# A change to a kernel

A Trainium2 kernel in raw Bass. Each change is traced through the code before it is run; then its result is given, and at the end why.

## The inputs

From the reference program:

~~~python
kernel_name = 'mk_xattn_seq_d2_seqx_r8_81db83'
~~~

The reference program's inputs, by name, type and shape:

~~~text
x: float32 [64, 64, 256]
ctx_2048: float32 [64, 64, 256]
mask_1x1xSxS2_fc1: float32 [1, 1, 64, 64]
mask_Bx1xSxS2_ff1: float32 [64, 1, 64, 64]
L0_xattn_ln1_s: float32 [256]
L0_xattn_ln1_b: float32 [256]
L0_xattn_w_qkv: float32 [256, 768]
L0_xattn_b_qkv: float32 [768]
L0_xattn_w_ao: float32 [256, 256]
L0_xattn_b_ao: float32 [256]
L0_xattn_ln2_s: float32 [256]
L0_xattn_ln2_b: float32 [256]
L0_xattn_w_q: float32 [256, 256]
L0_xattn_b_q: float32 [256]
L0_xattn_w_kv: float32 [256, 512]
L0_xattn_b_kv: float32 [512]
L0_xattn_w_co: float32 [256, 256]
L0_xattn_b_co: float32 [256]
L0_xattn_ln3_s: float32 [256]
L0_xattn_ln3_b: float32 [256]
L0_xattn_w1: float32 [256, 1024]
L0_xattn_b1: float32 [1024]
L0_xattn_w2: float32 [1024, 256]
L0_xattn_b2: float32 [256]
L1_xattn_ln1_w: float32 [256]
L1_xattn_ln1_b: float32 [256]
L1_xattn_ln2_w: float32 [256]
L1_xattn_ln2_b: float32 [256]
L1_xattn_maa_x: float32 [256]
L1_xattn_maa_w1: float32 [256, 160]
L1_xattn_maa_w2: float32 [5, 32, 256]
L1_xattn_maa_stack: float32 [1, 5, 256]
L1_xattn_time_decay: float32 [256]
L1_xattn_td_w1: float32 [256, 64]
L1_xattn_td_w2: float32 [64, 256]
L1_xattn_u: float32 [32, 8, 1]
L1_xattn_Wr: float32 [256, 256]
L1_xattn_Wk: float32 [256, 256]
L1_xattn_Wv: float32 [256, 256]
L1_xattn_Wg: float32 [256, 256]
L1_xattn_Wo: float32 [256, 256]
L1_xattn_gn_w: float32 [256]
L1_xattn_gn_b: float32 [256]
L1_xattn_ffn_maa_k: float32 [256]
L1_xattn_ffn_maa_r: float32 [256]
L1_xattn_Wfk: float32 [256, 256]
L1_xattn_Wfr: float32 [256, 256]
L1_xattn_Wfv: float32 [256, 256]
~~~

## The kernel

This version passes the check below. Parts that the changes do not touch are left out, as marked.

~~~python
import concourse.bass as bass
from concourse import mybir
from contextlib import ExitStack
import numpy as np
FP32 = mybir.dt.float32
ALU = mybir.AluOpType
ACT = mybir.ActivationFunctionType
AX = mybir.AxisListType
B, S, C = 64, 64, 256
P = 128
HALVES = C // P
TILES = B * S // P
# ... lines 13 to 20 left out
RH, RS = 32, 8
HPH = RH // HALVES
DM, DD, NMIX = 32, 64, 5
COLS = {}
for _name, _n in (("ln1_s", 2), ("ln1_b", 2), ("b_q_self", 2), ("b_k_self", 2), ("b_v_self", 2),
                  ("ln2_s", 2), ("ln2_b", 2), ("b_q_cross", 2), ("b_k_cross", 2), ("b_v_cross", 2),
                  ("ln3_s", 2), ("ln3_b", 2), ("b1", 8), ("r_ln1_w", 2), ("r_ln1_b", 2),
                  ("r_ln2_w", 2), ("r_ln2_b", 2), ("maa_x", 2), ("maa_stack", 2 * NMIX),
# ... lines 29 to 34 left out
def later(n):
    return not isinstance(n, int) or n > 0
# ... lines 37 to 138 left out
def attention_phase(core, cross):
# ... lines 140 to 147 left out
    with ExitStack() as ctx:
# ... lines 149 to 160 left out
        heads = sb("heads", [P, C])
# ... lines 162 to 164 left out
        tr, qk, vv, proj = (core.banks[i] for i in (0, 1, 2, 7))
        tr, trh = tr[:, 0:C], tr[:, C:2 * C]
# ... lines 167 to 214 left out
        def _(pe):
            def transpose_in(t):
# ... lines 217 to 221 left out
                for half in range(HALVES):
                    last = nc.tensor.transpose(tr[:, half * P:(half + 1) * P], xn[:, half * P:(half + 1) * P],
# ... lines 224 to 275 left out
            def transpose_heads(t):
# ... lines 277 to 279 left out
                for half in range(HALVES):
                    last = nc.tensor.transpose(trh[:, half * P:(half + 1) * P], heads[:, half * P:(half + 1) * P],
# ... lines 282 to 322 left out
        def _(act):
# ... lines 324 to 328 left out
            def copy_ln(t):
# ... lines 330 to 334 left out
                for half in range(HALVES):
                    last = nc.scalar.activation(lnT[:, half, :], tr[:, half * P:(half + 1) * P], ACT.Identity,
# ... lines 337 to 372 left out
            def exps(t):
# ... lines 374 to 376 left out
                nc.scalar.activation(probs[:, :], z[:, :, :].rearrange("p h k -> p (h k)"),
                                     ACT.Exp).then_inc(probs_ready, 1)
# ... lines 379 to 431 left out
        def _(dve):
# ... lines 433 to 449 left out
            def divide(t):
# ... lines 451 to 459 left out
                for b in range(BPT):
                    rows = slice(b * S, (b + 1) * S)
                    last = nc.vector.tensor_tensor(
                        heads[rows, :].rearrange("p (r e d) -> p r e d", e=2, d=HD),
# ... lines 464 to 488 left out
def gelu_phase(core):
# ... lines 490 to 493 left out
    with ExitStack() as ctx:
# ... lines 495 to 499 left out
        tr = core.banks[0:2]
# ... lines 501 to 514 left out
        def _(pe):
            def transpose(s):
                pe.wait_ge(xn_ready, s + 1)
                if later(s):
                    pe.wait_ge(ln_ready, s)
                for half in range(HALVES):
                    for j in range(n4):
                        last = nc.tensor.transpose(tr[half][:, j * P:(j + 1) * P],
                                                   xn[:, j, half * P:(half + 1) * P], core.ident[:, :])
                last.then_inc(xnT_ready, 1)
# ... lines 525 to 555 left out
        def _(act):
            def copy_in(s):
                act.wait_ge(xnT_ready, s + 1)
                for half in range(HALVES):
                    last = nc.scalar.activation(lnT[:, half, :], tr[half], ACT.Identity,
                                                scale=col(core, "ln3_s", half), bias=col(core, "ln3_b", half))
                last.then_inc(ln_ready, 1)
# ... lines 563 to 569 left out
            copy_in(0)
            gelus(0)
            copy_in(1)
            with act.Fori(1, runs - 1) as s:
                gelus(s)
                copy_in(s + 1)
# ... lines 576 to 596 left out
                for j in range(n4):
                    t = s * n4 + j
                    dve.wait_ge(x_ready, t + 1)
                    nc.vector.bn_stats(core.stats[:, ds(t, 6)], core.x[:, ds(t, C)])
            normalise(0)
            normalise(1)
            add_residual(0)
            with dve.Fori(1, runs - 1) as s:
                normalise(s + 1)
                add_residual(s)
            add_residual(runs - 1)
MIX = (1, 0, 3, 2, 4)
NW, NK, NR, NV, NG = range(NMIX)
CH = 2
RT = CH * P
RB = RT // S
RUNS = B * S // RT
JG = 2
GROUPS_R = HALVES * RS // JG
def recurrence_phase(core):
    nc = core.nc
    w = core.w
    with ExitStack() as ctx:
        def sb(name, shape):
            return ctx.enter_context(nc.sbuf_tensor(f"rec_{name}", shape, FP32))
        xn = sb("xn", [P, CH, C])
        xa = sb("xa", [P, HALVES, RB, S + 1])
        sx = sb("sx", [P, HALVES, RB, S])
        xin = sb("xin", [P, HALVES, RT])
        mixer_a, mixer_b = sb("mixer_a", [P, RT]), sb("mixer_b", [DM, RT])
        mixed = sb("mixed", [P, 2, HALVES, RT])
        xm = sb("xm", [P, 2, HALVES, RT])
        decay_in = sb("decay_in", [DD, RT])
        decay_exp = sb("decay_exp", [P, HALVES * RB, S])
        gate_tanh = sb("gate_tanh", [P, HALVES * RT])
        kT = sb("kT", [P, 2, HALVES, RB, S])
        rT = sb("rT", [P, 2, HALVES, RT])
        vT = sb("vT", [P, 2, HALVES, RT])
        wT = sb("wT", [P, 2, HALVES * RB, S])
        bonus = sb("bonus", [P, HALVES, RT])
        v_tok = sb("v_tok", [P, CH * C])
        bonus_sum = sb("bonus_sum", [P, CH * RH])
        st = sb("st", [P, GROUPS_R, JG, RB, S])
        o = sb("o", [P, CH * C])
        o_sq = sb("o_sq", [P, CH * C])
        mean = sb("mean", [P, CH * RH])
        tr, small = core.banks[0], core.banks[1]
        mix_banks, proj_banks = core.banks[2:4], core.banks[4:6]
        v_bank, o_bank = core.banks[6], core.banks[7]
        names = ("xn_ready xnT_ready xa_ready first_slot sx_ready xin_ready mixer_ready mixer_tanh mix_ready mixed_ready "
                 "xm_ready decay_ready decay_tanh proj_ready copied gate_ready gate_done decay_expd w_ready v_tok_ready v_tok_copied "
                 "bonus_ready bonus_sum_ready bonus_sum_copied vj_ready kv_ready slot_ready scanned read_ready summed "
                 "o_bonus o_ready mean_ready mean_scaled o_stored sq_ready var_stored").split()
        sem = dict(zip(names, semaphores(nc, ctx, *(f"rec_{n}" for n in names))))
        (xn_ready, xnT_ready, xa_ready, first_slot, sx_ready, xin_ready, mixer_ready, mixer_tanh, mix_ready, mixed_ready,
         xm_ready, decay_ready, decay_tanh, proj_ready, copied, gate_ready, gate_done, decay_expd, w_ready, v_tok_ready, v_tok_copied,
         bonus_ready, bonus_sum_ready, bonus_sum_copied, vj_ready, kv_ready, slot_ready, scanned, read_ready, summed,
         o_bonus, o_ready, mean_ready, mean_scaled, o_stored, sq_ready, var_stored) = (sem[n] for n in names)
        block = ctx.enter_context(nc.Block())
        def bodies(eng, body):
            body(0, 0, True, True)
            body(1, 1, True, True)
            with eng.Fori(1, RUNS // 2 - 1) as i:
                body(2 * i, 0, True, True)
                body(2 * i + 1, 1, True, True)
            body(RUNS - 2, 0, True, False)
            body(RUNS - 1, 1, False, False)
        @block.gpsimd
        def _(pool):
            with pool.Fori(0, RUNS) as s:
                for m in range(NMIX):
                    pool.wait_ge(mixed_ready, s * NMIX + m + 1)
                    if m >= 2:
                        pool.wait_ge(proj_ready, s * NMIX + m - 1)
                    nc.gpsimd.tensor_tensor(
                        xm[:, m % 2, :, :].rearrange("p h (b t) -> p (h b) t", t=S),
                        mixed[:, m % 2, :, :].rearrange("p h (b t) -> p (h b) t", t=S),
                        xa[:, :, :, 1:S + 1].rearrange("p h b t -> p (h b) t"), ALU.add).then_inc(xm_ready, 1)
        @block.tensor
        def _(pe):
            def transpose(s):
# ... lines 678 to 683 stand in the diff
                        last = nc.tensor.transpose(tr[:, a:a + P], xn[:, c, half * P:(half + 1) * P], core.ident[:, :])
                last.then_inc(xnT_ready, 1)
            def mixer(s):
                pe.wait_ge(xin_ready, s + 1)
                if later(s):
                    pe.wait_ge(v_tok_copied, s)
                for kb in range(HALVES):
                    nc.tensor.matmul(small[:, 0:RT], w["maa_w1"][:, kb, 0:P], xin[:, kb, :],
                                     start=(kb == 0), stop=(kb == HALVES - 1))
                for kb in range(HALVES):
                    last = nc.tensor.matmul(small[0:DM, RT:2 * RT], w["maa_w1"][:, kb, P:P + DM], xin[:, kb, :],
                                            start=(kb == 0), stop=(kb == HALVES - 1))
                last.then_inc(mixer_ready, 1)
            def mix(s, m):
                if m == 0:
                    pe.wait_ge(mixer_tanh, s + 1)
                if later(s) or m >= 2:
                    pe.wait_ge(mixed_ready, s * NMIX + m - 1)
                f = MIX[m]
                rows = slice(f * DM, (f + 1) * DM) if f < 4 else slice(0, DM)
                w2, x = (core.maa_w2a, mixer_a) if f < 4 else (core.maa_w2b, mixer_b)
                for half in range(HALVES):
                    last = nc.tensor.matmul(mix_banks[m % 2][:, half * RT:(half + 1) * RT],
                                            w2[rows, half * P:(half + 1) * P], x[rows, :], start=True, stop=True)
                last.then_inc(mix_ready, 1)
            def project(s, m):
# ... lines 710 to 715 stand in the diff
                    last.then_inc(proj_ready, 1)
                    return
# ... lines 718 to 724 stand in the diff
                    pe.wait_ge(copied, s * 3 + m - 2)
                for half in range(HALVES):
                    for kb in range(HALVES):
                        last = nc.tensor.matmul(bank[:, half * RT:(half + 1) * RT], w[name][:, kb, half * P:(half + 1) * P],
                                                xm[:, m % 2, kb, :], start=(kb == 0), stop=(kb == HALVES - 1))
# ... lines 730 to 747 stand in the diff
                        last = nc.tensor.matmul(tr[:, a:a + HPH], bonus[:, half, c * P:(c + 1) * P],
                                                core.head_sum[:, :], start=True, stop=True)
# ... lines 750 to 755 stand in the diff
                    last = nc.tensor.matmul(v_bank[:, jj * RT:(jj + 1) * RT], core.spread[:, j0 + jj, :],
                                            vT[:, u, half, :], start=True, stop=True)
                last.then_inc(vj_ready, 1)
            def sum_heads(s, n):
                half, j0 = n // (RS // JG), n % (RS // JG) * JG
                pe.wait_ge(read_ready, s * GROUPS_R + n + 1)
                if n == 0 and later(s):
                    pe.wait_ge(o_ready, s)
                for c in range(CH):
                    for jj in range(JG):
                        a = c * C + (half * RS + j0 + jj) * HPH
# ... lines 767 to 788 stand in the diff
            def copy_in(s):
                act.wait_ge(xnT_ready, s + 1)
                if later(s):
                    act.wait_ge(xm_ready, s * NMIX)
                for half in range(HALVES):
                    last = nc.scalar.activation(xa[:, half, :, 1:S + 1],
                                                tr[:, half * RT:(half + 1) * RT].rearrange("p (b t) -> p b t", t=S),
                                                ACT.Identity, scale=col(core, "r_ln1_w", half),
                                                bias=col(core, "r_ln1_b", half))
                last.then_inc(xa_ready, 1)
            def mixer(s):
                act.wait_ge(mixer_ready, s + 1)
                nc.scalar.activation(mixer_a[:, :], small[:, 0:RT], ACT.Tanh)
                nc.scalar.activation(mixer_b[:, :], small[0:DM, RT:2 * RT], ACT.Tanh).then_inc(mixer_tanh, 1)
            def copy(s, u, m):
                act.wait_ge(proj_ready, s * NMIX + m + 1)
                bank = proj_banks[m % 2]
                if m == NW:
                    nc.scalar.activation(decay_in[:, :], tr[0:DD, 0:RT], ACT.Tanh).then_inc(decay_tanh, 1)
                elif m == NG:
                    nc.scalar.activation(gate_tanh[:, :], bank, ACT.Tanh, scale=0.5).then_inc(gate_ready, 1)
                elif m == NK:
                    nc.scalar.activation(kT[:, u, :, :, :].rearrange("p h b t -> p (h b t)"), bank,
                                         ACT.Copy).then_inc(copied, 1)
                else:
                    dst = rT if m == NR else vT
                    nc.scalar.activation(dst[:, u, :, :].rearrange("p h t -> p (h t)"), bank, ACT.Copy).then_inc(copied, 1)
            def decay(s, u):
# ... lines 817 to 823 stand in the diff
                nc.scalar.activation(wT[:, u, :, 1:S], decay_exp[:, :, 0:S - 1], ACT.Exp, scale=-1.0).then_inc(w_ready, 1)
            def tokens(s):
                act.wait_ge(v_tok_ready, s + 1)
                if later(s):
                    act.wait_ge(o_bonus, s)
                nc.scalar.activation(v_tok[:, :], small, ACT.Copy).then_inc(v_tok_copied, 1)
                act.wait_ge(bonus_sum_ready, s + 1)
                nc.scalar.activation(bonus_sum[:, :], tr[:, 0:CH * RH], ACT.Copy).then_inc(bonus_sum_copied, 1)
            def square(s):
                act.wait_ge(o_stored, s + 1)
# ... lines 834 to 853 stand in the diff
            def normalise(s):
                if later(s):
                    dve.wait_ge(xnT_ready, s)
                for c in range(CH):
                    t = s * CH + c
                    last = nc.vector.tensor_scalar(xn[:, c, :], core.x[:, ds(t, C)], core.rstd[:, ds(t, 1)],
                                                   core.neg_mean[:, ds(t, 1)], ALU.mult, ALU.add)
                last.then_inc(xn_ready, 1)
            def shift(s):
                if later(s):
                    dve.wait_ge(xm_ready, s * NMIX)
                nc.vector.tensor_copy(xa[:, :, :, 0], core.state_rows[:, 1, :, ds(s, RB)]).then_inc(first_slot, 1)
                dve.wait_ge(xa_ready, s + 1)
                dve.wait_ge(first_slot, s + 1)
                nc.vector.tensor_tensor(sx[:, :, :, :].rearrange("p h b t -> p (h b) t"),
                                        xa[:, :, :, 0:S].rearrange("p h b t -> p (h b) t"),
                                        xa[:, :, :, 1:S + 1].rearrange("p h b t -> p (h b) t"),
                                        ALU.subtract).then_inc(sx_ready, 1)
                dve.wait_ge(sx_ready, s + 1)
                if later(s):
                    dve.wait_ge(mixer_ready, s)
                for half in range(HALVES):
                    last = nc.vector.scalar_tensor_tensor(
                        out=xin[:, half, :].rearrange("p (b t) -> p b t", t=S), in0=sx[:, half, :, :],
                        scalar=col(core, "maa_x", half), in1=xa[:, half, :, 1:S + 1], op0=ALU.mult, op1=ALU.add)
                last.then_inc(xin_ready, 1)
            def mix(s, m):
                dve.wait_ge(mix_ready, s * NMIX + m + 1)
                if later(s) or m >= 2:
                    dve.wait_ge(xm_ready, s * NMIX + m - 1)
                for half in range(HALVES):
                    last = nc.vector.scalar_tensor_tensor(
                        out=mixed[:, m % 2, half, :], in0=mix_banks[m % 2][:, half * RT:(half + 1) * RT],
                        scalar=col(core, "maa_stack", MIX[m] * HALVES + half),
                        in1=sx[:, half, :, :].rearrange("p b t -> p (b t)"), op0=ALU.add, op1=ALU.mult)
                last.then_inc(mixed_ready, 1)
            def gate(s):
                dve.wait_ge(gate_ready, s + 1)
                nc.vector.scalar_tensor_tensor(out=core.gate[:, ds(s, HALVES * RT)], in0=gate_tanh[:, :], scalar=1.0,
                                               in1=proj_banks[NG % 2], op0=ALU.add, op1=ALU.mult).then_inc(gate_done, 1)
            def make_bonus(s, u):
                dve.wait_ge(copied, s * 3 + 2)
                if later(s):
                    dve.wait_ge(bonus_sum_ready, s)
                for half in range(HALVES):
                    last = nc.vector.scalar_tensor_tensor(
                        out=bonus[:, half, :], in0=rT[:, u, half, :], scalar=col(core, "u", half),
                        in1=kT[:, u, half, :, :].rearrange("p b t -> p (b t)"), op0=ALU.mult, op1=ALU.mult)
                last.then_inc(bonus_ready, 1)
            def recur(s, u, n):
                half, j0 = n // (RS // JG), n % (RS // JG) * JG
                g = s * GROUPS_R + n
                dve.wait_ge(vj_ready, g + 1)
                if later(s):
                    dve.wait_ge(summed, g + 1 - GROUPS_R)
                if n == 0:
                    dve.wait_ge(copied, s * 3 + 3)
                    dve.wait_ge(w_ready, s + 1)
                nc.vector.tensor_copy(st[:, n, :, :, 0], core.state0[:, half * RS + j0:half * RS + j0 + JG, ds(s, RB)])
                nc.vector.tensor_tensor(
                    st[:, n, :, :, 1:S], v_bank.rearrange("p (j b t) -> p j b t", j=JG, t=S)[:, :, :, 0:S - 1],
                    kT[:, u, half, :, 0:S - 1].unsqueeze(1).to_broadcast([P, JG, RB, S - 1]),
                    ALU.mult).then_inc(kv_ready, 1)
                dve.wait_ge(kv_ready, g + 1)
                for jj in range(JG):
                    states = st[:, n, jj, :, :].rearrange("p b t -> p (b t)")
                    last = nc.vector.tensor_tensor_scan(
                        states, wT[:, u, half * RB:(half + 1) * RB, :].rearrange("p b t -> p (b t)"), states, 0.0,
                        ALU.mult, ALU.add)
                last.then_inc(scanned, 1)
                dve.wait_ge(scanned, g + 1)
# ... lines 925 to 939 stand in the diff
                dve.wait_ge(o_ready, s + 1)
                nc.vector.tensor_reduce(out=mean[:, :], in_=heads, op=ALU.add, axis=AX.X).then_inc(mean_ready, 1)
                dve.wait_ge(mean_ready, s + 1)
                nc.vector.tensor_scalar(mean[:, :], mean[:, :], 1.0 / RS, None, ALU.mult).then_inc(mean_scaled, 1)
                dve.wait_ge(mean_scaled, s + 1)
                nc.vector.tensor_tensor(core.o[:, ds(s, CH * C)].rearrange("p (h j) -> p h j", j=RS), heads,
                                        mean[:, :].unsqueeze(2).to_broadcast([P, CH * RH, RS]),
                                        ALU.subtract).then_inc(o_stored, 1)
            def sum_squares(s):
                dve.wait_ge(sq_ready, s + 1)
                nc.vector.tensor_reduce(out=core.var[:, ds(s, CH * RH)], in_=o_sq[:, :].rearrange("p (h j) -> p h j", j=RS),
                                        op=ALU.add, axis=AX.X).then_inc(var_stored, 1)
# ... lines 952 to 965 stand in the diff
                if more:
                    gate(s + 1)
            nc.vector.memset(wT[:, :, :, 0], 0.0)
            normalise(0)
            shift(0)
            for m in range(NMIX):
                mix(0, m)
            make_bonus(0, 0)
            gate(0)
            normalise(1)
            bodies(dve, body)
            sum_squares(RUNS - 1)
def run_pairs(eng, body):
    body(0, 0)
    body(1, 1)
    with eng.Fori(1, RUNS // 2 - 2) as i:
        body(2 * i, 0)
        body(2 * i + 1, 1)
    for s in range(RUNS - 4, RUNS):
        body(s, s % 2)
def run_there(s):
    return not isinstance(s, int) or s < RUNS
def gate_phase(core):
    nc = core.nc
    with ExitStack() as ctx:
        def sb(name, shape):
            return ctx.enter_context(nc.sbuf_tensor(f"gate_{name}", shape, FP32))
        rstd = sb("rstd", [P, TILES * RH])
        on = sb("on", [P, 2, CH * C])
        onT = sb("onT", [P, 2, HALVES * RT])
        yT = sb("yT", [P, 2, HALVES * RT])
        tr, proj = core.banks[0:2], core.banks[2:4]
        (std_ready, rstd_ready, on_ready, onT_ready, onT_copied, y_ready, proj_ready, x_ready) = semaphores(
            nc, ctx, *(f"gate_{s}" for s in ("std_ready", "rstd_ready", "on_ready", "onT_ready", "onT_copied",
                                             "y_ready", "proj_ready", "x_ready")))
        block = ctx.enter_context(nc.Block())
        @block.tensor
        def _(pe):
            def transpose(s, u):
                pe.wait_ge(on_ready, s + 1)
                if later(s - 1):
                    pe.wait_ge(onT_copied, s - 1)
                for half in range(HALVES):
                    for c in range(CH):
                        a = half * RT + c * P
                        last = nc.tensor.transpose(tr[u][:, a:a + P], on[:, u, c * C + half * P:c * C + (half + 1) * P],
                                                   core.ident[:, :])
                last.then_inc(onT_ready, 1)
            def project(s, u):
                pe.wait_ge(y_ready, s + 1)
                if later(s - 1):
                    pe.wait_ge(x_ready, s - 1)
                for c in range(CH):
                    for kb in range(HALVES):
                        a = kb * RT + c * P
                        last = nc.tensor.matmul(proj[u][:, c * C:(c + 1) * C], yT[:, u, a:a + P], core.w["WoT"][:, kb, :],
                                                start=(kb == 0), stop=(kb == HALVES - 1))
                last.then_inc(proj_ready, 1)
            def body(s, u):
                if run_there(s + 2):
                    transpose(s + 2, u)
                project(s, u)
            transpose(0, 0)
            transpose(1, 1)
            run_pairs(pe, body)
        @block.scalar
        def _(act):
            def copy(s, u):
                act.wait_ge(onT_ready, s + 1)
                if later(s - 1):
                    act.wait_ge(y_ready, s - 1)
                for half in range(HALVES):
                    last = nc.scalar.activation(onT[:, u, half * RT:(half + 1) * RT],
                                                tr[u][:, half * RT:(half + 1) * RT],
                                                ACT.Identity, scale=col(core, "gn_w", half), bias=col(core, "gn_b", half))
                last.then_inc(onT_copied, 1)
            nc.scalar.activation(rstd[:, :], core.var[:, :], ACT.Sqrt, scale=1.0 / RS,
                                 bias=core.eps[:, :]).then_inc(std_ready, 1)
            run_pairs(act, copy)
        @block.vector
        def _(dve):
            def scale(s, u):
                if later(s - 1):
                    dve.wait_ge(onT_ready, s - 1)
                nc.vector.tensor_tensor(on[:, u, :].rearrange("p (h j) -> p h j", j=RS),
                                        core.o[:, ds(s, CH * C)].rearrange("p (h j) -> p h j", j=RS),
                                        rstd[:, ds(s, CH * RH)].unsqueeze(2).to_broadcast([P, CH * RH, RS]),
# ... lines 1053 to 1088 left out
def channel_phase(core, out):
    nc = core.nc
    w = core.w
    with ExitStack() as ctx:
# ... lines 1093 to 1101 left out
        tr, key, recept, value = (core.banks[2 * i:2 * i + 2] for i in range(4))
# ... lines 1103 to 1124 left out
        def _(pe):
            def transpose(s, u):
                pe.wait_ge(xn_ready, s + 1)
                if later(s - 1):
                    pe.wait_ge(xc_ready, s - 1)
                for half in range(HALVES):
                    for c in range(CH):
                        a = half * RT + c * P
                        last = nc.tensor.transpose(tr[u][:, a:a + P], xn[:, u, c, half * P:(half + 1) * P],
                                                   core.ident[:, :])
                last.then_inc(xnT_ready, 1)
# ... lines 1136 to 1177 left out
        def _(act):
            def copy_in(s, u):
                act.wait_ge(xnT_ready, s + 1)
                if later(s - 1):
                    act.wait_ge(mixed_ready, s - 1)
                for half in range(HALVES):
                    last = nc.scalar.activation(xc[:, u, half, :, 1:S + 1],
                                                tr[u][:, half * RT:(half + 1) * RT].rearrange("p (b t) -> p b t", t=S),
                                                ACT.Identity, scale=col(core, "r_ln2_w", half),
                                                bias=col(core, "r_ln2_b", half))
                last.then_inc(xc_ready, 1)
# ... lines 1189 to 1197 left out
            def body(s, u):
                if run_there(s + 2):
                    copy_in(s + 2, u)
                if run_there(s + 1):
                    nonlinear(s + 1, 1 - u)
            copy_in(0, 0)
            copy_in(1, 1)
# ... lines 1205 to 1207 left out
        def _(dve):
# ... lines 1209 to 1234 left out
            def finish(s, u):
                dve.wait_ge(value_ready, s + 1)
                dve.wait_ge(rr_ready, s + 1)
                nc.vector.tensor_tensor(rr[:, u, :], value[u], rr[:, u, :], ALU.mult).then_inc(rv_ready, 1)
                dve.wait_ge(rv_ready, s + 1)
                xs = core.x[:, ds(s, CH * C)]
                nc.vector.tensor_tensor(xs, rr[:, u, :], xs, ALU.add).then_inc(out_ready, 1)
            def body(s, u):
                if later(s):
                    finish(s - 1, 1 - u)
# ... lines 1245 to 1254 left out
            finish(RUNS - 1, 1)
FIRST_WEIGHTS = {"w_qkv": (2, 3 * C), "w_ao": (2, C), "w_q": (2, C), "w_kv": (2, 2 * C), "w_co": (2, C),
                 "w1": (2, F1), "w2": (8, C)}
SECOND_WEIGHTS = {"maa_w1": (2, NMIX * DM), "td_w1": (2, DD), "WrT": (2, C), "WkT": (2, C), "WvT": (2, C),
                  "WgT": (2, C), "WoT": (2, C), "WfkT": (2, C), "WfrT": (2, C), "WfvT": (2, C)}
def build(nc, dram, out):
    core = Core()
    core.nc, core.dram = nc, dram
    with ExitStack() as ctx:
# ... lines 1264 to 1299 left out
        core.spread = sb("spread", [P, RS, P])
# ... lines 1301 to 1303 left out
        core.state0 = sb("state0", [P, HALVES * RS, B])
# ... lines 1305 to 1314 left out
def lay_out(inputs):
# ... lines 1316 to 1332 left out
    out = {
# ... lines 1334 to 1341 left out
        "head_sum": np.ascontiguousarray((p[:, None] // RS == np.arange(HPH)[None, :]).astype(np.float32)),
    }
    q = np.arange(P)
    same_head = (p[:, None] // RS == q[None, :] // RS)
    out["spread"] = np.ascontiguousarray(np.stack(
        [(same_head & (p[:, None] % RS == j)).astype(np.float32) for j in range(RS)], axis=1))
    out["maa_w2"] = np.ascontiguousarray(a[L1 + "maa_w2"].reshape(NMIX * DM, C))
    out["td_w2"] = np.ascontiguousarray(a[L1 + "td_w2"])
    out["state_rows"] = np.ascontiguousarray(ctx[:, 0:2, :].reshape(B, 2, HALVES, P).transpose(3, 1, 2, 0))
    out["state0"] = np.ascontiguousarray(
        ctx[:, 2:2 + RS, :].reshape(B, HALVES, P, RS).transpose(2, 1, 3, 0).reshape(P, HALVES * RS, B))
# ... lines 1353 to 1368 left out
~~~

## The check

Each version is built for the chip and then run in the instruction-level simulator with its race detector on. The run must end, and the outputs must be finite and agree with the reference within bounds. A version can fail by a data race, a semaphore race, a deadlock, NaN or inf, wrong values, a read of memory that it has not written, or a refusal by the build. The simulator fills memory that was never written with NaN and refuses most reads of bytes that still belong to an earlier tile.

## Change 1, to the kernel above

~~~diff
--- before.py
+++ after.py
@@ -678,6 +678,7 @@
                 pe.wait_ge(xn_ready, s + 1)
                 if later(s):
                     pe.wait_ge(bonus_sum_copied, s)
+                    pe.wait_ge(decay_expd, s)
                 for half in range(HALVES):
                     for c in range(CH):
                         a = half * RT + c * P
@@ -710,6 +711,8 @@
                 pe.wait_ge(xm_ready, s * NMIX + m + 1)
                 if m == NW:
                     pe.wait_ge(xa_ready, s + 1)
+                    if later(s):
+                        pe.wait_ge(bonus_sum_copied, s)
                     for kb in range(HALVES):
                         last = nc.tensor.matmul(tr[0:DD, 0:RT], w["td_w1"][:, kb, :], xm[:, m % 2, kb, :],
                                                 start=(kb == 0), stop=(kb == HALVES - 1))
@@ -718,7 +721,7 @@
                 name = {NK: "WkT", NR: "WrT", NV: "WvT", NG: "WgT"}[m]
                 bank = proj_banks[m % 2]
                 if later(s) and m == NK:
-                    pe.wait_ge(w_ready, s)
+                    pe.wait_ge(copied, s * 3)
                 if later(s) and m == NR:
                     pe.wait_ge(gate_done, s)
                 if m >= 3:
@@ -730,18 +733,22 @@
                 last.then_inc(proj_ready, 1)
             def decay(s):
                 pe.wait_ge(decay_tanh, s + 1)
-                pe.wait_ge(copied, s * 3 + 3)
-                for half in range(HALVES):
-                    last = nc.tensor.matmul(proj_banks[NV % 2][:, half * RT:(half + 1) * RT],
+                for half in range(HALVES):
+                    last = nc.tensor.matmul(tr[:, half * RT:(half + 1) * RT],
                                             core.td_w2[:, half * P:(half + 1) * P], decay_in[:, :], start=True, stop=True)
                 last.then_inc(decay_ready, 1)
-            def tokens(s, u):
+            def tokens(s, u, more):
+                pe.wait_ge(mixer_tanh, s + 1)
                 for c in range(CH):
                     for half in range(HALVES):
                         a = c * C + half * P
                         last = nc.tensor.transpose(small[:, a:a + P], vT[:, u, half, c * P:(c + 1) * P], core.ident[:, :])
                 last.then_inc(v_tok_ready, 1)
                 pe.wait_ge(bonus_ready, s + 1)
+                if more:
+                    pe.wait_ge(xa_ready, s + 2)
+                else:
+                    pe.wait_ge(decay_expd, s + 1)
                 for c in range(CH):
                     for half in range(HALVES):
                         a = c * RH + half * HPH
@@ -750,6 +757,8 @@
                 last.then_inc(bonus_sum_ready, 1)
             def spread(s, u, n):
                 half, j0 = n // (RS // JG), n % (RS // JG) * JG
+                if n == 0:
+                    pe.wait_ge(copied, s * 3 + 3)
                 if later(s) or n:
                     pe.wait_ge(kv_ready, s * GROUPS_R + n)
                 for jj in range(JG):
@@ -767,22 +776,35 @@
                         rows = st[:, n, jj, :, :].rearrange("p b t -> p (b t)")[:, c * P:(c + 1) * P]
                         last = nc.tensor.matmul(o_bank[:, a:a + HPH], rows, core.head_sum[:, :], start=True, stop=True)
                 last.then_inc(summed, 1)
-            def front(s, u):
-                return [lambda: transpose(s), lambda: mixer(s), lambda: mix(s, 0),
-                        lambda: (mix(s, 1), project(s, 0)), lambda: (mix(s, 2), project(s, 1)),
-                        lambda: (mix(s, 3), project(s, 2)), lambda: (mix(s, 4), project(s, 3)),
-                        lambda: (project(s, 4), decay(s)), lambda: tokens(s, u)]
             def body(s, u, more, _):
-                pieces = front(s + 1, 1 - u) if more else [lambda: None] * 9
                 for n in range(GROUPS_R):
                     spread(s, u, n)
                     if n:
                         sum_heads(s, n - 1)
-                    pieces[n]()
+                    if n == 0 and more:
+                        transpose(s + 1)
+                    if n == 1:
+                        tokens(s, u, more)
+                    if n == 2 and more:
+                        mixer(s + 1)
+                    if n >= 3 and more:
+                        mix(s + 1, n - 3)
+                    if n >= 4 and more:
+                        project(s + 1, n - 4)
+                    if n == 6 and more:
+                        decay(s + 1)
                 sum_heads(s, GROUPS_R - 1)
-                pieces[8]()
-            for piece in front(0, 0):
-                piece()
+                if more:
+                    project(s + 1, NG)
+            transpose(0)
+            mixer(0)
+            for m in range(NMIX):
+                mix(0, m)
+                if m:
+                    project(0, m - 1)
+                if m == NMIX - 1:
+                    decay(0)
+            project(0, NG)
             bodies(pe, body)
         @block.scalar
         def _(act):
@@ -817,7 +839,7 @@
                 act.wait_ge(decay_ready, s + 1)
                 for half in range(HALVES):
                     last = nc.scalar.activation(decay_exp[:, half * RB:(half + 1) * RB, :].rearrange("p b t -> p (b t)"),
-                                                proj_banks[NV % 2][:, half * RT:(half + 1) * RT], ACT.Exp,
+                                                tr[:, half * RT:(half + 1) * RT], ACT.Exp,
                                                 bias=col(core, "time_decay", half))
                 last.then_inc(decay_expd, 1)
                 act.wait_ge(decay_expd, s + 1)
@@ -834,20 +856,22 @@
                 if later(s):
                     act.wait_ge(var_stored, s)
                 nc.scalar.activation(o_sq[:, :], core.o[:, ds(s, CH * C)], ACT.Square).then_inc(sq_ready, 1)
-            def front(s, u):
-                copy_in(s)
+            def projections(s, u):
                 mixer(s)
-                for m in range(NMIX):
+                for m in (NW, NK, NR):
                     copy(s, u, m)
                 decay(s, u)
+                for m in (NV, NG):
+                    copy(s, u, m)
             def body(s, u, more, _):
                 if more:
-                    front(s + 1, 1 - u)
+                    copy_in(s + 1)
+                tokens(s)
+                if more:
+                    projections(s + 1, 1 - u)
                 square(s)
-                if more:
-                    tokens(s + 1)
-            front(0, 0)
-            tokens(0)
+            copy_in(0)
+            projections(0, 0)
             bodies(act, body)
         @block.vector
         def _(dve):
@@ -925,15 +949,17 @@
                 states = st[:, n, :, :, :].rearrange("p j b t -> p j (b t)")
                 nc.vector.tensor_tensor(states, states, rT[:, u, half, :].unsqueeze(1).to_broadcast([P, JG, RT]),
                                         ALU.mult).then_inc(read_ready, 1)
-            def finish(s):
+            def add_bonus(s):
                 dve.wait_ge(v_tok_copied, s + 1)
                 dve.wait_ge(bonus_sum_copied, s + 1)
-                heads = o[:, :].rearrange("p (h j) -> p h j", j=RS)
-                nc.vector.tensor_tensor(heads, v_tok[:, :].rearrange("p (h j) -> p h j", j=RS),
+                nc.vector.tensor_tensor(o[:, :].rearrange("p (h j) -> p h j", j=RS),
+                                        v_tok[:, :].rearrange("p (h j) -> p h j", j=RS),
                                         bonus_sum[:, :].unsqueeze(2).to_broadcast([P, CH * RH, RS]),
                                         ALU.mult).then_inc(o_bonus, 1)
+            def finish(s):
                 dve.wait_ge(o_bonus, s + 1)
                 dve.wait_ge(summed, s * GROUPS_R + GROUPS_R)
+                heads = o[:, :].rearrange("p (h j) -> p h j", j=RS)
                 by_half = o[:, :].rearrange("p (q h j) -> p q h j", q=CH * HALVES, j=RS)
                 nc.vector.tensor_tensor(by_half, o_bank.rearrange("p (q j h) -> p q h j", q=CH * HALVES, j=RS), by_half,
                                         ALU.add).then_inc(o_ready, 1)
@@ -952,14 +978,16 @@
             def body(s, u, more, norm):
                 for n in range(GROUPS_R):
                     recur(s, u, n)
-                    if more and n == 0:
+                    if n == 0 and more:
                         shift(s + 1)
-                    if more and n >= 2 and n < 7:
-                        mix(s + 1, n - 2)
                     if n == 1 and later(s):
                         sum_squares(s - 1)
-                    if norm and n == 7:
+                    if n == 1 and norm:
                         normalise(s + 2)
+                    if n == 2:
+                        add_bonus(s)
+                    if n >= 3 and more:
+                        mix(s + 1, n - 3)
                 if more:
                     make_bonus(s + 1, 1 - u)
                 finish(s)
~~~

### Trace

1. The hunks, in order.
   - PE `transpose`: keeps `pe.wait_ge(bonus_sum_copied, s)` as context and adds a wait on `decay_expd`; it writes `tr` (bank 0).
   - PE `project`: for NW, adds a `bonus_sum_copied` wait before writing `tr`; for NK, `w_ready` becomes `copied >= 3s`.
   - PE `decay`: drops the wait `copied >= 3s+3`; output moves from bank 5 to `tr`.
   - PE `tokens`: gains a `mixer_tanh` wait (bank 1), then `xa_ready >= s+2` or `decay_expd >= s+1` before the bonus sums in `tr`.
   - PE `spread`: at n == 0 waits for `copied >= 3s+3`.
   - PE schedule: `front` is removed; `body` places `transpose(s+1)` at n=0, `tokens(s)` at n=1, `mixer(s+1)` at n=2, then mixes, projections and decay. The prologue has no `tokens(0)`.
   - ACT `decay`: reads `tr`.
   - ACT schedule: `copy_in(s+1)`, `tokens(s)`, `projections(s+1)`, `square(s)`; decay comes before the V and G copies.
   - DVE: `finish` is split into `add_bonus` and `finish`; in `body`, mixes move to n >= 3, `normalise` to n=1 and `add_bonus` to n=2.

2. Constants: RT = 256, RB = 4, RUNS = 16, GROUPS_R = 8, NMIX = 5. `proj_banks` are banks 4 and 5: K and V use bank 5, R and G use bank 4, and W uses `tr`. Every PSUM result here is at most 512 fp32, one 2 KiB bank.

3. Does the prologue complete? PE: `transpose(0)` waits `xn_ready >= 1`, given by DVE `normalise(0)`; the `later(0)` waits are skipped. ACT `copy_in(0)` raises `xa_ready` to 1. DVE `shift(0)` gives `xin_ready` 1, PE `mixer(0)` gives `mixer_ready` 1, and ACT `mixer(0)` gives `mixer_tanh` 1.
   The mix chain runs with Pool: `project(0,0)` needs `xm_ready >= 1` and `xa_ready >= 1`. `project(0,3)` needs `copied >= 1`, the K copy. ACT copies W, K, R without needing V. `decay(0)` waits `decay_tanh >= 1`, given by the W copy.
   That closes: ACT does not reach its own `decay_ready >= 1` wait before supplying what PE needs. `project(0, NG)` needs `copied >= 2`, the R copy, already made. ACT then copies V and G, so `copied` = 3 and `gate_ready` = 1.

4. Is the prologue free of a `tr` conflict? The W matmul follows `xa_ready >= 1`, incremented by the ACT read of the transposes; the decay matmul follows `decay_tanh >= 1`, the ACT read of W's result. ACT reads the decay product after `decay_ready >= 1`. PE writes `tr` again only in `transpose(1)`, guarded by `decay_expd >= 1`. Bank 5: decay no longer touches it, and V follows K's copy. These orders are carried by semaphores attached to the reading instructions, or, for `decay_ready`, to the writing matmul.

5. PE `body(0, 0, True, True)`, n=0: `spread(0,0,0)` waits `copied >= 3`, met, and `later(0) or n` is false, so there is no kv wait. It raises `vj_ready` to 1. `n` is 0, so no `sum_heads`. Next comes `transpose(1)`, since `n == 0 and more`.

6. `transpose(1)` waits: `xn_ready >= 2` is met by DVE's `normalise(1)` in its prologue. `later(1)` is true, so `bonus_sum_copied >= 1`. Who increments it? The only increment is in ACT `tokens(s)`, on the `bonus_sum` copy, one per run. Formerly the ACT prologue called `tokens(0)` and PE's `front(0, 0)` called it too, so the value 1 was produced before PE body 0. Both calls are gone from the prologues now.

7. Can ACT `tokens(0)` run anyway? ACT `body(0)` first calls `copy_in(1)`, which waits `xnT_ready >= 2`. That increment is at the end of PE `transpose(1)`. So ACT stops before `tokens(0)`. Even if it reached it, `tokens(0)` needs `v_tok_ready >= 1` and `bonus_sum_ready >= 1`, both raised only by PE `tokens(0)`, now at n=1, after `transpose(1)` in PE's program. The cycle: PE `transpose(1)` waits for `bonus_sum_copied` 1; ACT waits for PE `transpose(1)`; PE `tokens(0)` lies behind PE's own wait.

8. Could another argument value rescue it? The context line is `pe.wait_ge(bonus_sum_copied, s)` with the function's s = 1, so the threshold is 1 while the count is 0. A threshold one lower would match the new order, in which `tokens(s)` follows `transpose(s+1)` and itself waits `xa_ready >= s+2`. The printed line does not have that threshold.
   The new W-projection wait, `bonus_sum_copied >= s+1` for run s+1, sits at n=4, after `tokens(s)`, and could be met; only the wait in `transpose` cannot.

9. DVE meanwhile: `recur(0,0,0)` has `vj_ready` 1, `copied` 3 and `w_ready` 1, and finishes. `shift(1)` first waits `xm_ready >= 5`, met after run 0's Pool adds, copies the first slot, then waits `xa_ready >= 2`, which needs ACT `copy_in(1)`. DVE stops too. Pool waits `mixed_ready >= 6`, from DVE mix of run 1. All four engines stand still.

10. Does anything fail earlier? `gate(0)` reads bank 4 after `gate_ready`; PE would next write bank 4 only in a later projection. `spread(0,0,0)` writes bank 6, untouched by others until `vj_ready`. `shift(1)`'s write of `xa[:, :, :, 0]` comes after Pool's five adds by `xm_ready >= 5`, and run 0's DVE reads of `xa` are complete because `xin_ready` fed the mixer chain. ACT `decay` writes `wT[:, 0, :, 1:S]`, a region apart from the memset's column 0. Operands stay legal: a matmul into `tr` and an ACT read of PSUM, both allowed. No race, unwritten read or refusal is seen before the stall.

11. The remaining places (`tokens` against `mixer` in bank 1, `add_bonus` against `finish` in `o`, the last run) are never reached. The stall occurs at PE's first loop body on every schedule, without dependence on timing. The forecast is a hang at `pe.wait_ge(bonus_sum_copied, s)` with s = 1.

Verdict before the run: it deadlocks (chance of passing: 2 in 100).

### Result

The version deadlocked.

~~~text
DeadlockException: Deadlock detected!
simulate(): machine quiescent with 6 timeline(s) still parked — deadlock:
  Core 0: ACT waits for PE, PE waits for ACT.
  The program has branches, so an instruction said to be still to come may never run.
  Core 0: ACT is stuck at I-3115 (EventSemaphore, just before kernel.py:816): rec_xnT_ready (Sem179) is 1 and must be >= 2. PE I-2238 (Matmult, kernel.py:685) would add 1, but comes 4 instructions after I-2234, where PE is stuck; 4 more instructions would add to it.
  Core 0: PE is stuck at I-2234 (EventSemaphore, just before kernel.py:685): rec_bonus_sum_copied (Sem201) is 0 and must be >= 1. ACT I-3121 (Activation, kernel.py:853) would add 1, but comes 4 instructions after I-3115, where ACT is stuck; 5 more instructions would add to it.
  Core 0: SP is stuck at I-4394 (EventSemaphore): barrier_Pool_Activation_PE_DVE_SP_release (Sem97) is 0 and must be >= 1. PL I-4397 (EventSemaphore) would add 4, but comes 17 instructions after I-2152, where PL is stuck; 3 more instructions would add to it.
  Core 0: PL is stuck at I-2152 (TensorTensor, kernel.py:671): rec_mixed_ready (Sem187) is 5 and must be >= 6. DVE I-3411 (TensorScalarPtr, kernel.py:909) would add 1, but comes 26 instructions after I-3372, where DVE is stuck; 24 more instructions would add to it.
  Core 0: DVE is stuck at I-3372 (EventSemaphore, just before kernel.py:892): rec_xa_ready (Sem180) is 1 and must be >= 2. ACT I-3117 (Activation, kernel.py:816) would add 1, but comes 2 instructions after I-3115, where ACT is stuck; 4 more instructions would add to it.
~~~

## Trying a fix

Steps 6 to 8 found it: PE I-2234 in `transpose(1)` needs Sem201 at 1 while ACT I-3115 needs Sem179 at 2. The order needs the decay read; `project` already waits for the earlier bonus copy, so the stale wait goes.

~~~diff
--- before.py
+++ after.py
@@ -678,5 +678,4 @@
                 pe.wait_ge(xn_ready, s + 1)
                 if later(s):
-                    pe.wait_ge(bonus_sum_copied, s)
                     pe.wait_ge(decay_expd, s)
                 for half in range(HALVES):
~~~

`transpose(s+1)` now waits for `decay_expd >= s+1`, the last read of `tr`. Its earlier bonus copy was already awaited by `project(s, NW)`, so no reader is lost. `transpose(1)` then frees `copy_in(1)`, `tokens(0)` and `shift(1)`. The risk is a hidden race or stall in the reordered body or the last run; the recount of banks 1, 4 and 5, `copied` and `o` finds none. Chance of passing: 90 in 100.

The patched version passed the check.

The pass confirms that the printed order completes in the simulator without the stale wait; the patched version was not run on a chip. The patch cures the fault and gives up neither an overlap nor a part of the change, since the wait it deletes was a context line of the diff. In `transpose(1)` there is no earlier bonus copy to protect. For later runs, `project` keeps its added `bonus_sum_copied` wait. The printed code shows no other place to mend.

## Why change 1 failed

The deciding rule comes from the code: two engines deadlock when each waits for an increment that stands behind the other's wait in program order. Before the change, the prologues of PE and ACT ran `tokens(0)`, so the bonus sums of a run stood ahead of `transpose` of the next run in PE's program, and their copy stood ahead of `copy_in` of the next run in ACT's.

A chip would hang too (not run): the Trainium skill's page on debugging hangs names unsatisfiable semaphore waits as a usual cause.

The trace in hindsight. The forecast of the trace was right. Steps 6 and 7 decided it, and what they rest on holds: the threshold 1 against the count 0, and ACT's `copy_in(1)` ahead of `tokens(0)`. One clause of step 6 says too much: in the old order the value 1 need not have been produced before PE's body 0, since PE did not wait for ACT's copy until `transpose(1)`; it was only sure to come, because neither engine's `tokens(0)` stood behind that wait. The stall also bears out step 3, that the prologue completes, and step 10, that nothing fails before it. Step 8 considered a threshold one lower; the patched version shows that the wait can go altogether. Step 11 left the later places untraced; the pass of the patched version settles them for the simulator only, not for the chip.

To carry over. When a change moves a stage of run s behind a stage of run s + 1 on one engine, recompute the wait thresholds of both stages, the one moved and the one it now follows, and check at the first loop trip that the increment is not behind the wait through another engine.
